# A change to a kernel

A Trainium2 kernel in raw Bass. Each change is traced through the code before it is run; then its result is given, and at the end why.

## The inputs

From the reference program:

~~~python
kernel_name = 'mk_cond_resid_d2_seqx_r8_57bb48'
~~~

The reference program's inputs, by name, type and shape:

~~~text
x: float32 [128, 32, 128]
cond_8: float32 [128, 8]
L0_cond_W_base: float32 [128, 128]
L0_cond_b_base: float32 [128]
L0_cond_As: float32 [8, 16, 128]
L0_cond_Bs: float32 [8, 128, 16]
L1_cond_skill_gate: float32 [8, 128, 512]
L1_cond_skill_up: float32 [8, 128, 512]
L1_cond_skill_down: float32 [8, 512, 128]
L1_cond_shared_gate: float32 [128, 512]
L1_cond_shared_up: float32 [128, 512]
L1_cond_shared_down: float32 [512, 128]
~~~

## The kernel

This version passes the check below. Parts that the changes do not touch are left out, as marked.

~~~python
from contextlib import ExitStack
import concourse.bass as bass
from concourse import mybir
ALU = mybir.AluOpType
ACT = mybir.ActivationFunctionType
AX = mybir.AxisListType
ET = mybir.EngineType
F16 = mybir.dt.float16
F32 = mybir.dt.float32
I32 = mybir.dt.int32
ABSMAX = bass.bass_isa.ReduceOp.absmax
ds = bass.ds
P = 128
# ... lines 14 to 16 left out
MASKED = -3.0e38
def ceil_div(a, b):
    return -(-a // b)
class Stage:
# ... lines 21 to 27 stand in the diff
        self.hidden_lo = [sem(f"{name}_hidden_lo_{c}") for c in range(chunks)]
        self.down = sem(f"{name}_down")
        self.taken = sem(f"{name}_taken")
def lora_moe_kernel(nc, x, cond, w_base, b_base, lora_a, lora_b, skill_gate, skill_up, skill_down,
                    shared_gate, shared_up, shared_down, out):
    B, S, C = x.shape
    E, R, _ = lora_a.shape
    F = shared_gate.shape[1]
# ... lines 36 to 38 left out
    TILE = 512
    TB = TILE // S
    NT = B * S // TILE
    SUB = TILE // P
    QB = P // S
    CHUNKS = F // P
    XRING = 4
    FIRST = 5
    LATER = NT - FIRST
    GROUP = 12
    GW = GROUP * S
    GQ = GW // P
    BLOCKS = (2 * B + E * (GROUP - 1)) // GROUP
    SLOTS = BLOCKS * GROUP
# ... lines 53 to 59 stand in the diff
            return ctx.enter_context(nc.sbuf_tensor(name, shape, dt))
        def psum(name, shape):
            return ctx.enter_context(nc.psum_tensor(name, shape, F32))
        def sem(name):
            return ctx.enter_context(nc.semaphore(name))
        expert_out = nc.dram_tensor("expert_out", [SLOTS, S, C], F32, kind="Internal").ap()
        ps_gate = psum("ps_gate", [P, 2, TILE])
        ps_up = psum("ps_up", [P, 2, TILE])
        ps_down = psum("ps_down", [P, 2, TILE])
        ps_misc = psum("ps_misc", [P, 2, TILE])
        ps_xt, ps_lora, ps_x1 = ps_gate, ps_up, ps_down
        ident = sb("ident", [P, P], F32)
# ... lines 72 to 80 left out
        quarter = sb("quarter", [P, QB], F32)
        block_slot = sb("block_slot", [1, BLOCKS, E - 1], F32)
# ... lines 83 to 87 left out
        ring = sb("ring", [P, XRING, SUB, C], F32)
        pair = sb("pair", [P, 2, TILE], F32)
        x1t = sb("x1t", [P, B * S], F32)
        x1s = sb("x1s", [P, B, 2, S], F16)
        w32 = sb("w32", [P, 3, E + 1, F], F32)
        w16 = sb("w16", [P, 3, (E + 1) * WSTRIDE], F16)
        base = sb("base", [P, FIRST, TILE], F32)
# ... lines 95 to 97 left out
        tmp_c = sb("tmp_c", [P, 16], F32)
# ... lines 99 to 102 left out
        ends = sb("ends", [P, E], F32)
# ... lines 104 to 109 left out
        dst_i = sb("dst_i", [1, SLOTS], I32)
        src_i = sb("src_i", [1, SLOTS], I32)
        exp_f = sb("exp_f", [1, BLOCKS], F32)
        exp_i = sb("exp_i", [1, BLOCKS], I32)
        slot_w = sb("slot_w", [P, BLOCKS * GQ], F32)
        peak = sb("peak", [P, 2, 4], F32)
        peak_all = sb("peak_all", [P, 2, 4], F32)
# ... lines 117 to 119 left out
        scale = sb("scale", [P, 2, 4], F32)
# ... lines 121 to 123 left out
        y_scale = sb("y_scale", [P, 2], F32)
        y_unit = sb("y_unit", [P, 2], F32)
        act_g = sb("act_g", [P, 2, TILE], F32)
        hid = sb("hid", [P, 2, TILE], F32)
        hid_hi = sb("hid_hi", [P, 2, CHUNKS, TILE], F16)
        hid_lo = sb("hid_lo", [P, 2, CHUNKS, TILE], F16)
        gathered = sb("gathered", [P, 2, GROUP, 2, S], F16)
# ... lines 131 to 136 stand in the diff
        x1_unit = pair
        slot_id = act_g[:, 0, 0:SLOTS]
        land_id = act_g[0:1, 1, 0:SLOTS]
        spare = ring[:].rearrange("p t q c -> p (t q c)")
        row_z, row_a, row_c = (spare[0:1, i * SLOTS:(i + 1) * SLOTS] for i in range(3))
        w_slot = spare[:, 3 * SLOTS:4 * SLOTS]
        cmp_b = spare[0:1, 4 * SLOTS:4 * SLOTS + BLOCKS * (E - 1)].rearrange(
# ... lines 144 to 147 left out
        gate_in, up_in, down_in = sem("gate_in"), sem("up_in"), sem("down_in")
# ... lines 149 to 155 left out
        maps_ready, rows_ps, rows_out, routed = (
            sem("maps_ready"), sem("rows_ps"), sem("rows_out"), sem("routed"))
        xt_ps, xt_out, lora_ps, lora_mixed, x1_ps, x1_out = (
            sem("xt_ps"), sem("xt_out"), sem("lora_ps"), sem("lora_mixed"), sem("x1_ps"),
            sem("x1_out"))
        peaks_a, peaks_b, peaks_all_a, peaks_all_b, scale_a, scale_b = (
            sem("peaks_a"), sem("peaks_b"), sem("peaks_all_a"), sem("peaks_all_b"),
            sem("scale_a"), sem("scale_b"))
        down_squares = sem("down_squares")
        x1_hi, x1_lo = sem("x1_hi"), sem("x1_lo")
# ... lines 166 to 173 stand in the diff
        x_dram = x.rearrange("b s c -> (b s) c").rearrange("(t q p) c -> t p q c", q=SUB, p=P)
        out_dram = out.rearrange("b s c -> (b s) c").rearrange("(t q p) c -> t p q c", q=SUB, p=P)
        rows_dram = expert_out[0:2 * B].rearrange("r s c -> (r s) c").rearrange(
            "(t q p) c -> t p q c", q=SUB, p=P)
        def values(engine, ap, least, most):
            _, v = nc.values_load_multi_w_load_instructions(
# ... lines 180 to 192 stand in the diff
        @block.sync
        def _(sp):
            sp.dma_start(cond_sb[:], cond).then_inc(cond_in, 16)
            sp.dma_start(wb_sb, w_base).then_inc(small_in, 16)
            sp.dma_start(la_sb, lora_a.rearrange("e r c -> (e r) c")).then_inc(small_in, 16)
            sp.dma_start(lb_sb.rearrange("o (e r) -> o e r", e=E), lora_b.rearrange("e o r -> o e r")).then_inc(small_in, 16)
            sp.dma_start(bias[:], b_base.rearrange("(o u) -> o u", u=1)).then_inc(small_in, 16)
            for r in range(XRING):
                sp.dma_start(ring[:, r], x_dram[r]).then_inc(x_in[r], 16)
            with sp.Fori(XRING, NT - XRING + 1, XRING) as t:
                for r in range(XRING):
                    sp.wait_ge(xt_ps, t - XRING + r + 1)
# ... lines 205 to 243 stand in the diff
            pe.wait_ge(consts, 1)
            pe.wait_ge(small_in, 64)
            pe.wait_ge(cond_in, 16)
            pe.transpose(ps_misc[:, 0, 0:P], wb_sb, ident[:])
            pe.transpose(ps_misc[:, 0, P:2 * P], la_sb, ident[:])
            pe.transpose(ps_misc[:, 0, 2 * P:3 * P], lb_sb, ident[:])
            pe.transpose(ps_misc[0:E, 0, 3 * P:4 * P], cond_sb[:], ident[:]).then_inc(small_tr, 1)
# ... lines 251 to 293 left out
            pe.matmul(ps_misc[0:1, 0, 0:SLOTS], b128_h[:], second_h[:], start=False, stop=True)
            pe.matmul(ps_misc[0:1, 1, 0:SLOTS], ones_h[:], below_h[:, 0], start=True, stop=True)
            pe.wait_ge(x1_out, NT)
            pe.matmul(ps_down[:, 1, 0:SLOTS], w_col[:, 0], slot1, start=True, stop=False)
# ... lines 298 to 339 stand in the diff
                return w16[:, kind, a:a + P]
# ... lines 341 to 386 stand in the diff
            def expert_block(k, j):
                par = (stage_b.parity + j) % 2
                first = isinstance(k, int) and k == 0
                if first:
                    now = values(ET.PE, exp_i[0:1, 0:1], 0, (E - 1) * WSTRIDE)[0]
# ... lines 392 to 421 stand in the diff
            act.dma_start(w32[:, 1, SHARED], shared_up).then_inc(shared_in, 16)
            act.dma_start(w32[:, 2, SHARED].rearrange("p (c h) -> p c h", c=CHUNKS),
                          shared_down.rearrange("(c p) h -> p c h", p=P)).then_inc(shared_in, 16)
            act.dma_start(w32[:, 2, 0:E].rearrange("p e (c h) -> p (e c) h", c=CHUNKS),
                          skill_down.rearrange("e (c p) h -> p (e c) h", p=P)).then_inc(down_in, 16)
            act.dma_start(w32[:, 0, 0:E], skill_gate.rearrange("e h i -> h e i")).then_inc(gate_in, 16)
            act.dma_start(w32[:, 1, 0:E], skill_up.rearrange("e h i -> h e i")).then_inc(up_in, 16)
# ... lines 429 to 444 left out
            def x_hi(t):
                split_hi(x1s[:, ds(t * TB, TB), 0], x1t[:, ds(t * TILE, TILE)].rearrange(
                    "p (b s) -> p b s", s=S), scale[:, 0, 0:1], x1_hi)
            def w_hi(kind, e, which, done):
                split_hi(w16[:, kind, ds(e * WSTRIDE, F)], w32[:, kind, ds(e, 1)].rearrange(
                    "p u f -> p (u f)"), scale[:, which, kind + 1:kind + 2], done)
            act.wait_ge(scale_a, 1)
            w_hi(0, SHARED, 0, ws_hi)
            x_hi(0)
# ... lines 454 to 460 stand in the diff
                elif not first:
                    act.wait_ge(st.hidden[CHUNKS + c - 2], k)
                elif prev is not None:
                    act.wait_ge(prev.hidden[CHUNKS + c - 2], prev.n)
                nc.scalar.activation(act_g[:, c % 2, 0:width], ps_gate[:, c % 2, 0:width],
                                     ACT.Gelu_apprx_tanh, scale=g_scale[:, which:which + 1]
                                     ).then_inc(st.gelu[c], 1)
            def hidden_hi(st, prev, k, c, par, width):
                act.wait_ge(st.hidden[c], k + 1)
                if c == 0:
                    if not isinstance(k, int) or k >= 2:
                        act.wait_ge(st.down, k - 1)
                    elif k == 0 and prev is not None:
# ... lines 474 to 510 stand in the diff
            chain = [0]
            def link(ins):
                chain[0] += 1
                ins.then_inc(dve_chain, 1)
                dve.wait_ge(dve_chain, chain[0])
# ... lines 516 to 613 left out
            def x_lo(t):
                b = ds(t * TB, TB)
                dve.wait_ge(x1_hi, t + 1)
                lo(x1s[:, b, 1], x1t[:, ds(t * TILE, TILE)].rearrange("p (b s) -> p b s", s=S),
                   scale[:, 0, 0:1], x1s[:, b, 0], x1_lo)
            def w_lo(kind, e, which, done):
                lo(w16[:, kind, ds(e * WSTRIDE + F, F)],
                   w32[:, kind, ds(e, 1)].rearrange("p u f -> p (u f)"),
                   scale[:, which, kind + 1:kind + 2], w16[:, kind, ds(e * WSTRIDE, F)], done)
            dve.wait_ge(ws_hi, 1)
            w_lo(0, SHARED, 0, ws_lo)
            x_lo(0)
            dve.wait_ge(ws_hi, 2)
            w_lo(1, SHARED, 0, ws_lo)
            dve.wait_ge(ws_hi, 3)
# ... lines 629 to 634 stand in the diff
                    dve.wait_ge(st.hidden_lo[c - 2], k + 1)
                elif not first:
                    dve.wait_ge(st.hidden_hi[CHUNKS + c - 2], k)
                    dve.wait_ge(st.hidden_lo[CHUNKS + c - 2], k)
                v.scalar_tensor_tensor(hid[:, c % 2, 0:width], ps_up[:, c % 2, 0:width],
                                       u_scale[:, which:which + 1], act_g[:, c % 2, 0:width],
                                       ALU.mult, ALU.mult).then_inc(st.hidden[c], 1)
            def hidden_lo(st, k, c, par, width):
                dve.wait_ge(st.hidden_hi[c], k + 1)
                v.tensor_tensor(hid_lo[:, par, c, 0:width], hid[:, c % 2, 0:width],
                                hid_hi[:, par, c, 0:width], ALU.subtract
                                ).then_inc(st.hidden_lo[c], 1)
            def stage_start(prev):
# ... lines 648 to 710 stand in the diff
                    ).then_inc(stage_b.taken, 1)
# ... lines 712 to 738 stand in the diff
            chain = [0]
            def link(ins):
                chain[0] += 1
                ins.then_inc(pool_chain, 1)
                pool.wait_ge(pool_chain, chain[0])
# ... lines 744 to 749 left out
            g.affine_select(out=adapter_rows[:], in_=adapter_rows[:], compare_op=ALU.is_ge, fill=0.0,
                            base=R - 1, pattern=[[-1, P]], channel_multiplier=R).then_inc(consts, 1)
# ... lines 752 to 771 left out
            link(g.affine_select(out=quarter[:], in_=quarter[:], compare_op=ALU.is_ge, fill=0.0,
                                 base=S - 1, pattern=[[S, QB]], channel_multiplier=-1))
# ... lines 774 to 777 left out
            link(g.tensor_scalar(below_h[:, 1], slot_id, pos[:, 1:2], None, ALU.is_gt))
            g.tensor_tensor(taken_h[:], slot1, slot2, ALU.add)
            g.tensor_copy(second_h[:], slot2)
            g.tensor_tensor(below_h[:, 0], below_h[:, 0], below_h[:, 1], ALU.add).then_inc(maps_ready, 1)
# ... lines 782 to 833 stand in the diff
        "L1_cond_shared_up", "L1_cond_shared_down"]
_OUT = ((128, 32, 128), "float32")
def kernel(**inputs):
# ... lines 837 to 852 left out
~~~

## The check

Each version is built for the chip and then run in the instruction-level simulator with its race detector on. The run must end, and the outputs must be finite and agree with the reference within bounds. A version can fail by a data race, a semaphore race, a deadlock, NaN or inf, wrong values, a read of memory that it has not written, or a refusal by the build. The simulator fills memory that was never written with NaN and refuses most reads of bytes that still belong to an earlier tile.

## Change 1, to the kernel above

~~~diff
--- before.py
+++ after.py
@@ -21,7 +21,8 @@
     def __init__(self, sem, name, n, chunks, parity):
         self.n, self.parity = n, parity
         self.last_parity = (parity + n - 1) % 2
-        self.gate_up = [sem(f"{name}_gate_up_{c}") for c in range(chunks)]
+        self.gate = [sem(f"{name}_gate_{c}") for c in range(chunks)]
+        self.up = [sem(f"{name}_up_{c}") for c in range(chunks)]
         self.gelu = [sem(f"{name}_gelu_{c}") for c in range(chunks)]
         self.hidden = [sem(f"{name}_hidden_{c}") for c in range(chunks)]
         self.hidden_hi = [sem(f"{name}_hidden_hi_{c}") for c in range(chunks)]
@@ -53,7 +54,10 @@
     FILLS = ceil_div(B, GROUP)
     LAND = 2 * B
     WSTRIDE = 2 * F
+    SP_SLOTS = GROUP - 2
     SHARED = E
+    FINALS = list(range(FIRST, NT)) + list(range(FIRST))
+    STORES = [FIRST] + list(range(FIRST)) + list(range(FIRST + 1, NT))
     assert FIRST % 2 == 1 and LATER % 2 == 1 and NT % XRING == 0 and GW % P == 0
     with ExitStack() as ctx:
         def sb(name, shape, dt):
@@ -131,6 +135,8 @@
         y_sb = sb("y_sb", [P, 2, GQ, C], F32)
         slot1 = hid[:, 0, 0:SLOTS]
         slot2 = hid[:, 1, 0:SLOTS]
+        back = w32[:].rearrange("p a e f -> p (a e f)")[:, 0:NT * 2 * TILE].rearrange(
+            "p (t h n) -> p t h n", h=2, n=TILE)
         x_scaled = y_sb[:].rearrange("p j q c -> p (j q c)")[:, 0:TILE]
         wb_sb, la_sb, lb_sb = (base[:, 2, i * P:i * P + P] for i in range(3))
         xt, mixed = pair, base[:, 0:2]
@@ -166,8 +172,8 @@
         ws_hi, ws_lo, we_hi, we_lo = sem("ws_hi"), sem("ws_lo"), sem("we_hi"), sem("we_lo")
         x1_unit_a, x1_unit_c = sem("x1_unit_a"), sem("x1_unit_c")
         slots_in, scattered = sem("slots_in"), [sem("scattered_0"), sem("scattered_1")]
-        back_in = [sem("back_in_0"), sem("back_in_1")]
-        back_sum, base_sum, stored = sem("back_sum"), sem("base_sum"), sem("stored")
+        back_in = [sem(f"back_in_{t}") for t in range(NT)]
+        back_sum, finished, stored = sem("back_sum"), sem("finished"), sem("stored")
         stage_a = Stage(sem, "first", FIRST, CHUNKS, 0)
         stage_b = Stage(sem, "block", BLOCKS, CHUNKS, (stage_a.last_parity + 1) % 2)
         stage_c = Stage(sem, "later", LATER, CHUNKS, (stage_b.last_parity + 1) % 2)
@@ -180,13 +186,22 @@
                 ap, engines=[engine], min_val=least, max_val=most,
                 skip_runtime_bounds_check_because="the routing gives values in these bounds")
             return v
-        def steps(e, n, step):
-            step(0, 0)
-            with e.Fori(1, n - 1 if n % 2 else n - 2, 2) as k:
-                step(k, 1)
-                step(k + 1, 0)
-            if n % 2 == 0:
-                step(n - 1, 1)
+        def steps(e, n, step, peel=2):
+            for k in range(peel):
+                step(k, k % 2)
+            turns = (n - peel) // 2
+            with e.Fori(peel, peel + 2 * turns - 1, 2) as k:
+                step(k, 0)
+                step(k + 1, 1)
+            if n % 2:
+                step(n - 1, 0)
+        def scatter(e, engine, k, j, first, count):
+            rows = values(engine, dst_i[0:1, ds(k * GROUP + first, count)], 0, SLOTS - 1)
+            e.wait_ge(stage_b.taken, k + 1)
+            for i in range(count):
+                q, part = divmod(first + i, QB)
+                e.dma_start(expert_out[ds(rows[i], 1)].rearrange("u s c -> (u s) c"),
+                            y_sb[S * part:S * part + S, j, q]).then_inc(scattered[j], 16)
         def share(n, i, of):
             return range(n * i // of, n * (i + 1) // of)
         block = ctx.enter_context(nc.Block())
@@ -205,39 +220,18 @@
                     sp.dma_start(ring[:, r], x_dram[ds(t + r, 1)].rearrange("u p q c -> p (u q) c")
                                  ).then_inc(x_in[r], 16)
             sp.wait_ge(routed, 1)
-            def scatter(k, j):
-                for a in range(0, GROUP, QB):
-                    rows = values(ET.SP, dst_i[0:1, ds(k * GROUP + a, QB)], 0, SLOTS - 1)
-                    if a == 0:
-                        sp.wait_ge(stage_b.taken, k + 1)
-                    for i in range(QB):
-                        sp.dma_start(
-                            expert_out[ds(rows[i], 1)].rearrange("u s c -> (u s) c"),
-                            y_sb[S * i:S * i + S, j, a // QB]).then_inc(scattered[j], 16)
-            steps(sp, BLOCKS, scatter)
+            steps(sp, BLOCKS, lambda k, j: scatter(sp, ET.SP, k, j, 0, SP_SLOTS))
             for j in range(2):
                 sp.wait_ge(scattered[j], 16 * BLOCKS // 2 * GROUP)
-            def fetch(t, j):
-                if 2 <= t < FIRST + 2:
-                    sp.wait_ge(base_sum, t - 1)
-                elif t >= 2:
-                    sp.wait_ge(stored, 16 * (t - 1))
+            for t in FINALS:
                 for h in range(2):
-                    sp.dma_start(ring[:, 2 * j + h],
-                                 rows_dram[h * NT + t]
-                                 ).then_inc(back_in[j], 16)
-            fetch(0, 0)
-            fetch(1, 1)
-            for t in range(NT):
-                if t < FIRST:
-                    sp.wait_ge(base_sum, t + 1)
-                    sp.dma_start(out_dram[t], base[:, t].rearrange("p (q c) -> p q c", q=SUB)
-                                 ).then_inc(stored, 16)
-                else:
-                    sp.wait_ge(stage_c.taken, t - FIRST + 1)
-                    sp.dma_start(out_dram[t], ring[:, 2 * (t % 2)]).then_inc(stored, 16)
-                if t + 2 < NT:
-                    fetch(t + 2, t % 2)
+                    sp.dma_start(back[:, t, h].rearrange("p (q c) -> p q c", q=SUB),
+                                 rows_dram[h * NT + t]).then_inc(back_in[t], 16)
+            for n, t in enumerate(STORES):
+                sp.wait_ge(finished, n + 1)
+                done = base[:, t] if t < FIRST else back[:, t, 0]
+                sp.dma_start(out_dram[t], done.rearrange("p (q c) -> p q c", q=SUB)
+                             ).then_inc(stored, 16)
             sp.wait_ge(stored, 16 * NT)
         @block.tensor
         def _(pe):
@@ -298,42 +292,38 @@
             pe.matmul(ps_down[:, 1, 0:SLOTS], w_col[:, 1], slot2, start=False, stop=True
                       ).then_inc(rows_ps, 1)
             def gate_up(st, prev, k, c, weights, moving):
-                first = isinstance(k, int) and k == 0
-                if c >= 2:
-                    pe.wait_ge(st.hidden[c - 2], k + 1)
-                elif not first:
-                    pe.wait_ge(st.hidden[CHUNKS + c - 2], k)
-                elif prev is not None:
-                    pe.wait_ge(prev.hidden[CHUNKS + c - 2], prev.n)
                 x_hi, x_lo, width = moving
-                for kind, bank in ((0, ps_gate), (1, ps_up)):
+                for kind, bank, reads, last, done in (
+                        (0, ps_gate, st.gelu, prev and prev.gelu, st.gate),
+                        (1, ps_up, st.hidden, prev and prev.hidden, st.up)):
+                    if c >= 2:
+                        pe.wait_ge(reads[c - 2], k + 1)
+                    elif not isinstance(k, int) or k > 0:
+                        pe.wait_ge(reads[CHUNKS + c - 2], k)
+                    elif prev is not None:
+                        pe.wait_ge(last[CHUNKS + c - 2], prev.n)
                     w_hi, w_lo = weights(kind, c * P), weights(kind, F + c * P)
                     o = bank[:, c % 2, 0:width]
                     pe.matmul(o, w_hi, x_hi, start=True, stop=False)
                     pe.matmul(o, w_hi, x_lo, start=False, stop=False)
-                    mm = pe.matmul(o, w_lo, x_hi, start=False, stop=True)
-                mm.then_inc(st.gate_up[c], 1)
-            def down(st, k, par, subs, weights, with_x1, last_sub):
-                if 0 in subs:
-                    for c in range(CHUNKS):
-                        pe.wait_ge(st.hidden_hi[c], k + 1)
-                        pe.wait_ge(st.hidden_lo[c], k + 1)
-                    if with_x1 is not None:
-                        pe.wait_ge(with_x1, k + 1)
-                for q in subs:
+                    pe.matmul(o, w_lo, x_hi, start=False, stop=True).then_inc(done[c], 1)
+            def down(st, k, par, c, weights, subs):
+                pe.wait_ge(st.hidden_hi[c], k + 1)
+                pe.wait_ge(st.hidden_lo[c], k + 1)
+                w_hi = weights(2, c * P)
+                for q in range(subs):
                     o = ps_down[:, par, q * P:q * P + P]
-                    for c in range(CHUNKS):
-                        h_hi = hid_hi[:, par, c, q * P:q * P + P]
-                        h_lo = hid_lo[:, par, c, q * P:q * P + P]
-                        w_hi, w_lo = weights(2, c * P), weights(2, F + c * P)
-                        pe.matmul(o, h_hi, w_hi, start=(c == 0), stop=False)
-                        pe.matmul(o, h_hi, w_lo, start=False, stop=False)
-                        mm = pe.matmul(o, h_lo, w_hi, start=False,
-                                       stop=(c == CHUNKS - 1 and with_x1 is None))
-                    if with_x1 is not None:
-                        mm = pe.matmul(o, x1_unit[:, par, q * P:q * P + P], ident[:],
-                                       start=False, stop=True)
-                if last_sub in subs:
+                    pe.matmul(o, hid_hi[:, par, c, q * P:q * P + P], w_hi,
+                              start=(c == 0 and q == 0), stop=False, skip_group_check=True)
+                    pe.matmul(o, hid_lo[:, par, c, q * P:q * P + P], w_hi,
+                              start=False, stop=False, skip_group_check=True)
+                w_lo = weights(2, F + c * P)
+                last = c == CHUNKS - 1
+                for q in range(subs):
+                    mm = pe.matmul(ps_down[:, par, q * P:q * P + P],
+                                   hid_hi[:, par, c, q * P:q * P + P], w_lo, start=False,
+                                   stop=last and st is stage_b, skip_group_check=True)
+                if last and st is stage_b:
                     mm.then_inc(st.down, 1)
             def shared_weights(kind, at):
                 a = SHARED * WSTRIDE + at
@@ -341,46 +331,31 @@
             def expert_weights(offset):
                 return lambda kind, at: w16[:, kind, at:][:, ds(offset, P)]
             def tile_moving(t):
-                xs = x1s[:, ds(t * TB, TB)]
+                xs = x1s[:, t * TB:t * TB + TB]
                 return xs[:, :, 0], xs[:, :, 1], TILE
             def block_moving(par):
                 return gathered[:, par, :, 0], gathered[:, par, :, 1], GW
-            def shared_down(st, k, par, subs, with_x1):
-                down(st, k, par, subs, shared_weights, with_x1, SUB - 1)
-            def block_down(k, par, subs, offset):
-                st = stage_b
-                weights = expert_weights(offset)
-                for c in range(CHUNKS):
-                    pe.wait_ge(st.hidden_hi[c], k + 1)
-                    pe.wait_ge(st.hidden_lo[c], k + 1)
-                    w_hi = weights(2, c * P)
-                    for q in subs:
-                        o = ps_down[:, par, q * P:q * P + P]
-                        pe.matmul(o, hid_hi[:, par, c, q * P:q * P + P], w_hi,
-                                  start=(c == 0 and q == 0), stop=False, skip_group_check=True)
-                        pe.matmul(o, hid_lo[:, par, c, q * P:q * P + P], w_hi,
-                                  start=False, stop=False, skip_group_check=True)
-                    w_lo = weights(2, F + c * P)
-                    for q in subs:
+            def shared_down(st, k, par, c, x1_ready):
+                down(st, k, par, c, shared_weights, SUB)
+                if c == CHUNKS - 1:
+                    pe.wait_ge(x1_ready, k + 1)
+                    for q in range(SUB):
                         mm = pe.matmul(ps_down[:, par, q * P:q * P + P],
-                                       hid_hi[:, par, c, q * P:q * P + P], w_lo, start=False,
-                                       stop=(c == CHUNKS - 1), skip_group_check=True)
-                mm.then_inc(st.down, 1)
+                                       x1_unit[:, par, q * P:q * P + P], ident[:],
+                                       start=False, stop=True, skip_group_check=True)
+                    mm.then_inc(st.down, 1)
             pe.wait_ge(ws_hi, 3)
             pe.wait_ge(ws_lo, 3)
-            def first_tile(k, j):
-                par = (stage_a.parity + j) % 2
+            for k in range(FIRST):
+                par = (stage_a.parity + k) % 2
                 pe.wait_ge(x1_hi, k + 1)
                 pe.wait_ge(x1_lo, k + 1)
-                m = tile_moving(k)
-                for c in range(CHUNKS):
-                    gate_up(stage_a, None, k, c, shared_weights, m)
-                    if c in (1, 2) and not (isinstance(k, int) and k == 0):
-                        subs = range(SUB // 2) if c == 1 else range(SUB // 2, SUB)
-                        shared_down(stage_a, k - 1, 1 - par, subs, x1_unit_a)
-                if isinstance(k, int):
-                    pe.wait_ge(rows_out, 1)
-            steps(pe, FIRST, first_tile)
+                for c in range(CHUNKS):
+                    gate_up(stage_a, None, k, c, shared_weights, tile_moving(k))
+                    if k == 1 and c == 0:
+                        pe.wait_ge(rows_out, 1)
+                    if k > 0:
+                        shared_down(stage_a, k - 1, 1 - par, c, x1_unit_a)
             pe.wait_ge(we_hi, 3 * E)
             pe.wait_ge(we_lo, 3 * E)
             pe.wait_ge(routed, 1)
@@ -392,30 +367,25 @@
                 else:
                     last, now = values(ET.PE, exp_i[0:1, ds(k - 1, 2)], 0, (E - 1) * WSTRIDE)
                 pe.wait_ge(slots_in, k + 1)
-                m = block_moving(par)
-                for c in range(CHUNKS):
-                    gate_up(stage_b, stage_a, k, c, expert_weights(now), m)
-                    if first and c in (1, 2):
-                        subs = range(SUB // 2) if c == 1 else range(SUB // 2, SUB)
-                        shared_down(stage_a, FIRST - 1, 1 - par, subs, x1_unit_a)
-                    if not first and c == 2:
-                        block_down(k - 1, 1 - par, range(GQ), last)
+                for c in range(CHUNKS):
+                    gate_up(stage_b, stage_a, k, c, expert_weights(now), block_moving(par))
+                    if first:
+                        shared_down(stage_a, FIRST - 1, 1 - par, c, x1_unit_a)
+                    else:
+                        down(stage_b, k - 1, 1 - par, c, expert_weights(last), GQ)
             steps(pe, BLOCKS, expert_block)
-            def later_tile(k, j):
-                par = (stage_c.parity + j) % 2
-                m = tile_moving(k + FIRST)
-                first = isinstance(k, int) and k == 0
-                if first:
-                    last = values(ET.PE, exp_i[0:1, BLOCKS - 1:BLOCKS], 0, (E - 1) * WSTRIDE)[0]
-                for c in range(CHUNKS):
-                    gate_up(stage_c, stage_b, k, c, shared_weights, m)
-                    if first and c == 2:
-                        block_down(BLOCKS - 1, 1 - par, range(GQ), last)
-                    if not first and c in (1, 2):
-                        subs = range(SUB // 2) if c == 1 else range(SUB // 2, SUB)
-                        shared_down(stage_c, k - 1, 1 - par, subs, x1_unit_c)
-            steps(pe, LATER, later_tile)
-            shared_down(stage_c, LATER - 1, stage_c.last_parity, range(SUB), x1_unit_c)
+            last = values(ET.PE, exp_i[0:1, BLOCKS - 1:BLOCKS], 0, (E - 1) * WSTRIDE)[0]
+            for k in range(LATER):
+                par = (stage_c.parity + k) % 2
+                for c in range(CHUNKS):
+                    gate_up(stage_c, stage_b, k, c, shared_weights, tile_moving(k + FIRST))
+                    if k > 0:
+                        shared_down(stage_c, k - 1, 1 - par, c, x1_unit_c)
+                    elif c < 2:
+                        for d in (2 * c, 2 * c + 1):
+                            down(stage_b, BLOCKS - 1, 1 - par, d, expert_weights(last), GQ)
+            for c in range(CHUNKS):
+                shared_down(stage_c, LATER - 1, stage_c.last_parity, c, x1_unit_c)
         @block.scalar
         def _(act):
             act.dma_start(w32[:, 0, SHARED], shared_gate).then_inc(shared_in, 16)
@@ -454,7 +424,7 @@
             w_hi(1, SHARED, 0, ws_hi)
             w_hi(2, SHARED, 0, ws_hi)
             def gelu(st, prev, k, c, width, which):
-                act.wait_ge(st.gate_up[c], k + 1)
+                act.wait_ge(st.gate[c], k + 1)
                 first = isinstance(k, int) and k == 0
                 if c >= 2:
                     act.wait_ge(st.hidden[c - 2], k + 1)
@@ -474,37 +444,49 @@
                         act.wait_ge(prev.down, prev.n - 1)
                 nc.scalar.activation(hid_hi[:, par, c, 0:width], hid[:, c % 2, 0:width], ACT.Copy
                                      ).then_inc(st.hidden_hi[c], 1)
-            def units(st, prev, k, j, width, which):
-                par = (st.parity + j) % 2
-                for c in range(CHUNKS):
-                    gelu(st, prev, k, c, width, which)
+            def x1_in_units(st, k, par, t, done):
+                if k >= 2:
+                    act.wait_ge(st.down, k - 1)
+                nc.scalar.activation(x1_unit[:, par], x1t[:, t * TILE:t * TILE + TILE], ACT.Copy,
+                                     scale=y_unit[:, 0:1]).then_inc(done, 1)
+            UNITS = FIRST * CHUNKS
+            for k in range(FIRST):
+                par = (stage_a.parity + k) % 2
+                for c in range(CHUNKS):
+                    n = k * CHUNKS + c
+                    gelu(stage_a, None, k, c, TILE, 0)
                     if c >= 1:
-                        hidden_hi(st, prev, k, c - 1, par, width)
-                hidden_hi(st, prev, k, CHUNKS - 1, par, width)
-            def x1_in_units(st, prev, k, par, t, done):
-                if not isinstance(k, int) or k >= 2:
-                    act.wait_ge(st.down, k - 1)
-                nc.scalar.activation(x1_unit[:, par], x1t[:, ds(t * TILE, TILE)], ACT.Copy,
-                                     scale=y_unit[:, 0:1]).then_inc(done, 1)
-            def first_tile_start(k, j):
-                units(stage_a, None, k, j, TILE, 0)
-                x1_in_units(stage_a, None, k, (stage_a.parity + j) % 2, k, x1_unit_a)
-            x_hi(1)
-            x_hi(2)
-            for k in range(FIRST):
-                first_tile_start(k, k % 2)
-                x_hi(k + NT - FIRST)
-                if k == 2:
-                    act.wait_ge(scale_b, 1)
-                    act.wait_ge(down_squares, 1)
-                if k >= 2:
-                    for n in share(3 * E, k - 2, FIRST - 2):
-                        w_hi(n % 3, n // 3, 1, we_hi)
-            steps(act, BLOCKS, lambda k, j: units(stage_b, stage_a, k, j, GW, 1))
-            def later_tile(k, j):
-                units(stage_c, stage_b, k, j, TILE, 0)
-                x1_in_units(stage_c, stage_b, k, (stage_c.parity + j) % 2, k + FIRST, x1_unit_c)
-            steps(act, LATER, later_tile)
+                        hidden_hi(stage_a, None, k, c - 1, par, TILE)
+                    if n % 2 == 0 and n // 2 + 1 < NT:
+                        x_hi(n // 2 + 1)
+                    if n == 4:
+                        act.wait_ge(scale_b, 1)
+                        act.wait_ge(down_squares, 1)
+                    if n >= 4:
+                        for i in share(3 * E, n - 4, UNITS - 4):
+                            w_hi(i % 3, i // 3, 1, we_hi)
+                hidden_hi(stage_a, None, k, CHUNKS - 1, par, TILE)
+            def expert_block(k, j):
+                par = (stage_b.parity + j) % 2
+                for c in range(CHUNKS):
+                    gelu(stage_b, stage_a, k, c, GW, 1)
+                    if c >= 1:
+                        hidden_hi(stage_b, stage_a, k, c - 1, par, GW)
+                    if c == 2 and not (isinstance(k, int) and k < 2):
+                        scatter(act, ET.Activation, k - 2, j, SP_SLOTS, GROUP - SP_SLOTS)
+                hidden_hi(stage_b, stage_a, k, CHUNKS - 1, par, GW)
+            steps(act, BLOCKS, expert_block, 4)
+            for k in range(LATER):
+                par = (stage_c.parity + k) % 2
+                x1_in_units(stage_c, k, par, k + FIRST, x1_unit_c)
+                for c in range(CHUNKS):
+                    gelu(stage_c, stage_b, k, c, TILE, 0)
+                    if c >= 1:
+                        hidden_hi(stage_c, stage_b, k, c - 1, par, TILE)
+                    if k == 0 and c in (1, 3):
+                        b = BLOCKS - 2 + c // 2
+                        scatter(act, ET.Activation, b, b % 2, SP_SLOTS, GROUP - SP_SLOTS)
+                hidden_hi(stage_c, stage_b, k, CHUNKS - 1, par, TILE)
         @block.vector
         def _(dve):
             v = nc.vector
@@ -629,6 +611,7 @@
             w_lo(2, SHARED, 0, ws_lo)
             def hidden(st, k, c, width, which):
                 dve.wait_ge(st.gelu[c], k + 1)
+                dve.wait_ge(st.up[c], k + 1)
                 first = isinstance(k, int) and k == 0
                 if c >= 2:
                     dve.wait_ge(st.hidden_hi[c - 2], k + 1)
@@ -648,63 +631,79 @@
                 for c in range(CHUNKS - 2, CHUNKS):
                     dve.wait_ge(prev.hidden_hi[c], prev.n)
                     dve.wait_ge(prev.hidden_lo[c], prev.n)
-            def units(st, k, j, width, which, own_lo, between):
-                par = (st.parity + j) % 2
-                for c in range(CHUNKS):
-                    hidden(st, k, c, width, which)
-                    if c >= 1 and own_lo:
-                        hidden_lo(st, k, c - 1, par, width)
-                    if c == 2 and between is not None:
-                        between()
-                if own_lo:
-                    hidden_lo(st, k, CHUNKS - 1, par, width)
             def take_base(k, par):
                 dve.wait_ge(stage_a.down, k + 1)
                 v.tensor_scalar(base[:, ds(k, 1)].rearrange("p u n -> p (u n)"), ps_down[:, par],
                                 y_scale[:, 0:1], None, ALU.mult).then_inc(stage_a.taken, 1)
-            units(stage_a, 0, 0, TILE, 0, False, lambda: x_lo(1))
-            x_lo(2)
-            dve.wait_ge(down_squares, 1)
-            root = peak[:, 1, 3:4].bitcast(I32)
-            link(v.tensor_scalar(root, tmp_c[:, 15:16].bitcast(I32), 1, None, ALU.arith_shift_right))
-            v.tensor_scalar(root, root, float(127 << 22), None, ALU.add)
-            dve.wait_ge(gate_in, 16)
-            dve.wait_ge(up_in, 16)
-            v.tensor_reduce(peak[:, 1, 2:3], w32[:, 1, 0:E].rearrange("p e f -> p (e f)"), AX.X,
-                            ALU.max, apply_absolute_value=True)
-            v.tensor_reduce(peak[:, 1, 1:2], w32[:, 0, 0:E].rearrange("p e f -> p (e f)"), AX.X,
-                            ALU.max, apply_absolute_value=True)
-            v.tensor_copy(peak[:, 1, 0:1], peak_all[:, 0, 0:1]).then_inc(peaks_b, 1)
-            units(stage_a, 1, 1, TILE, 0, False, lambda: take_base(0, stage_a.parity))
-            dve.wait_ge(maps_ready, 1)
-            dve.wait_ge(rows_out, 1)
-            link(v.tensor_scalar(row_c, row_z, 512.0, None, ALU.add))
-            link(v.scalar_tensor_tensor(row_c, row_z, 0.0, row_c, ALU.is_lt, ALU.mult))
-            link(v.scalar_tensor_tensor(row_a, row_z, 0.0, row_a, ALU.is_ge, ALU.mult))
-            link(v.tensor_tensor(dst_i[:], row_c, row_a, ALU.add))
-            link(v.tensor_scalar(src_i[:], dst_i[:], B - 1, None, ALU.bitwise_and))
-            link(v.tensor_tensor(cmp_b, block_slot[:], ends[0:1, 0:E - 1].rearrange(
-                "p (u e) -> p u e", u=1).broadcast_to([1, BLOCKS, E - 1]), ALU.is_ge))
-            link(v.tensor_reduce(exp_f[:], cmp_b, AX.X, ALU.add))
-            link(v.tensor_scalar(exp_i[:], exp_f[:], float(WSTRIDE), None, ALU.mult))
-            dve.wait_ge(peaks_all_b, 1)
-            scales(1, scale_b)
-            link(v.tensor_tensor(
-                w_slot.rearrange("p (n j) -> p n j", j=QB), w_slot.rearrange("p (n j) -> p n j", j=QB),
-                quarter[:].rearrange("p (u j) -> p u j", u=1).broadcast_to([P, BLOCKS * GQ, QB]),
-                ALU.mult))
-            link(v.tensor_reduce(slot_w[:], w_slot.rearrange("p (n j) -> p n j", j=QB), AX.X, ALU.add))
-            v.tensor_scalar(slot_w[:], slot_w[:], y_scale[:, 1:2], None, ALU.mult).then_inc(routed, 1)
-            for k in range(2, FIRST):
+            def x1_in_units(k, par):
+                if k >= 2:
+                    dve.wait_ge(stage_a.down, k - 1)
+                v.tensor_scalar(x1_unit[:, par], x1t[:, k * TILE:k * TILE + TILE], y_unit[:, 0:1],
+                                None, ALU.mult).then_inc(x1_unit_a, 1)
+            def experts_peaks():
+                dve.wait_ge(down_squares, 1)
+                root = peak[:, 1, 3:4].bitcast(I32)
+                link(v.tensor_scalar(root, tmp_c[:, 15:16].bitcast(I32), 1, None,
+                                     ALU.arith_shift_right))
+                v.tensor_scalar(root, root, float(127 << 22), None, ALU.add)
+                dve.wait_ge(gate_in, 16)
+                dve.wait_ge(up_in, 16)
+                for kind in (1, 0):
+                    v.tensor_reduce(peak[:, 1, kind + 1:kind + 2],
+                                    w32[:, kind, 0:E].rearrange("p e f -> p (e f)"), AX.X,
+                                    ALU.max, apply_absolute_value=True)
+                v.tensor_copy(peak[:, 1, 0:1], peak_all[:, 0, 0:1]).then_inc(peaks_b, 1)
+            def slot_tables():
+                link(v.tensor_scalar(row_c, row_z, 512.0, None, ALU.add))
+                link(v.scalar_tensor_tensor(row_c, row_z, 0.0, row_c, ALU.is_lt, ALU.mult))
+                link(v.scalar_tensor_tensor(row_a, row_z, 0.0, row_a, ALU.is_ge, ALU.mult))
+                link(v.tensor_tensor(dst_i[:], row_c, row_a, ALU.add))
+                link(v.tensor_scalar(src_i[:], dst_i[:], B - 1, None, ALU.bitwise_and))
+            def block_tables():
+                link(v.tensor_tensor(cmp_b, block_slot[:], ends[0:1, 0:E - 1].rearrange(
+                    "p (u e) -> p u e", u=1).broadcast_to([1, BLOCKS, E - 1]), ALU.is_ge))
+                link(v.tensor_reduce(exp_f[:], cmp_b, AX.X, ALU.add))
+                link(v.tensor_scalar(exp_i[:], exp_f[:], float(WSTRIDE), None, ALU.mult))
+                link(v.tensor_tensor(
+                    w_slot.rearrange("p (n j) -> p n j", j=QB),
+                    w_slot.rearrange("p (n j) -> p n j", j=QB),
+                    quarter[:].rearrange("p (u j) -> p u j", u=1).broadcast_to([P, BLOCKS * GQ, QB]),
+                    ALU.mult))
+                link(v.tensor_reduce(slot_w[:], w_slot.rearrange("p (n j) -> p n j", j=QB), AX.X,
+                                     ALU.add))
+                v.tensor_scalar(slot_w[:], slot_w[:], y_scale[:, 1:2], None, ALU.mult
+                                ).then_inc(routed, 1)
+            UNITS = FIRST * CHUNKS
+            for k in range(FIRST):
                 par = (stage_a.parity + k) % 2
-                units(stage_a, k, k % 2, TILE, 0, False, lambda: take_base(k - 1, 1 - par))
-                mine = share(3 * E, k - 2, FIRST - 2)
-                dve.wait_ge(we_hi, mine.stop)
-                for n in mine:
-                    w_lo(n % 3, n // 3, 1, we_lo)
+                for c in range(CHUNKS):
+                    n = k * CHUNKS + c
+                    hidden(stage_a, k, c, TILE, 0)
+                    if n == 0:
+                        experts_peaks()
+                    if n == 1:
+                        x_lo(1)
+                        dve.wait_ge(peaks_all_b, 1)
+                        scales(1, scale_b)
+                    if n == 2:
+                        dve.wait_ge(maps_ready, 1)
+                        slot_tables()
+                    if n == 3:
+                        x_lo(2)
+                        block_tables()
+                    if c == 0 and k >= 2:
+                        take_base(k - 2, par)
+                    if c == 1:
+                        x1_in_units(k, par)
+                    if n >= 5:
+                        mine = share(3 * E, n - 5, UNITS - 5)
+                        dve.wait_ge(we_hi, mine.stop)
+                        for i in mine:
+                            w_lo(i % 3, i // 3, 1, we_lo)
             def take_block(k, j, par):
                 dve.wait_ge(stage_b.down, k + 1)
-                dve.wait_ge(scattered[j], (k - j) * (8 * GROUP))
+                if not isinstance(k, int) or k >= 2:
+                    dve.wait_ge(scattered[j], (k - j) * (8 * GROUP))
                 v.tensor_tensor(y_sb[:, j], ps_down[:, par, 0:GW].rearrange(
                     "p (q c) -> p q c", q=GQ), slot_w[:, ds(k * GQ, GQ)].rearrange(
                         "p (q u) -> p q u", u=1).broadcast_to([P, GQ, C]), ALU.mult
@@ -712,27 +711,41 @@
             stage_start(stage_a)
             def expert_block(k, j):
                 par = (stage_b.parity + j) % 2
-                if isinstance(k, int) and k == 0:
-                    between = lambda: take_base(FIRST - 1, 1 - par)
-                else:
-                    between = lambda: take_block(k - 1, 1 - j, 1 - par)
-                units(stage_b, k, j, GW, 1, True, between)
-            steps(dve, BLOCKS, expert_block)
+                for c in range(CHUNKS):
+                    hidden(stage_b, k, c, GW, 1)
+                    if c >= 1:
+                        hidden_lo(stage_b, k, c - 1, par, GW)
+                    elif isinstance(k, int) and k < 2:
+                        take_base(FIRST - 2 + k, par)
+                    else:
+                        take_block(k - 2, j, par)
+                hidden_lo(stage_b, k, CHUNKS - 1, par, GW)
+            steps(dve, BLOCKS, expert_block, 4)
             def take_out(k, par):
                 dve.wait_ge(stage_c.down, k + 1)
                 dve.wait_ge(back_sum, k + 1)
-                tile = ring[:, 2 * ((FIRST + k) % 2)].rearrange("p q c -> p (q c)")
+                tile = back[:, FIRST + k, 0]
                 v.scalar_tensor_tensor(tile, ps_down[:, par], y_scale[:, 0:1], tile, ALU.mult,
-                                       ALU.add).then_inc(stage_c.taken, 1)
+                                       ALU.add).then_inc(finished, 1)
             stage_start(stage_b)
             for k in range(LATER):
                 par = (stage_c.parity + k) % 2
-                if k == 0:
-                    between = lambda: take_block(BLOCKS - 1, (BLOCKS - 1) % 2, 1 - par)
-                else:
-                    between = lambda: take_out(k - 1, 1 - par)
-                units(stage_c, k, k % 2, TILE, 0, True, between)
-            take_out(LATER - 1, stage_c.last_parity)
+                for c in range(CHUNKS):
+                    hidden(stage_c, k, c, TILE, 0)
+                    if c >= 1:
+                        hidden_lo(stage_c, k, c - 1, par, TILE)
+                    if k == 0 and c in (0, 2):
+                        b = BLOCKS - 2 + c // 2
+                        take_block(b, b % 2, (stage_b.parity + b) % 2)
+                    if k >= 2 and c == 1:
+                        take_out(k - 2, par)
+                hidden_lo(stage_c, k, CHUNKS - 1, par, TILE)
+            for t in range(FIRST):
+                dve.wait_ge(back_sum, LATER + t + 1)
+                v.tensor_tensor(base[:, t], base[:, t], back[:, t, 0], ALU.add
+                                ).then_inc(finished, 1)
+            for k in range(LATER - 2, LATER):
+                take_out(k, (stage_c.parity + k) % 2)
         @block.gpsimd
         def _(pool):
             g = nc.gpsimd
@@ -782,52 +795,55 @@
             pool.wait_ge(peaks_a, NT + 2)
             g.partition_all_reduce(peak_all[:, 0], peak[:, 0], P, ABSMAX).then_inc(peaks_all_a, 1)
             pool.wait_ge(scale_a, 1)
+            UNITS = FIRST * CHUNKS
+            XLO_UNITS = (3, 5, 7, 9, 11)
+            def x_lo(t):
+                pool.wait_ge(x1_lo, t)
+                link(g.tensor_tensor(x_scaled, x1t[:, t * TILE:t * TILE + TILE],
+                                     scale[:, 0, 0:1].broadcast_to([P, TILE]), ALU.mult))
+                pool.wait_ge(x1_hi, t + 1)
+                b = slice(t * TB, t * TB + TB)
+                g.tensor_tensor(x1s[:, b, 1], x_scaled.rearrange("p (b s) -> p b s", s=S),
+                                x1s[:, b, 0], ALU.subtract).then_inc(x1_lo, 1)
+            def gather(k, par, first, count):
+                src = values(ET.Pool, src_i[0:1, ds(k * GROUP + first, count)], 0, B - 1)
+                for i in range(count):
+                    cp = g.tensor_copy(
+                        gathered[:, par, first + i].rearrange("p h s -> p (h s)"),
+                        x1s[:, ds(src[i], 1)].rearrange("p u h s -> p (u h s)"))
+                if first + count == GROUP:
+                    cp.then_inc(slots_in, 1)
             for k in range(FIRST):
                 par = (stage_a.parity + k) % 2
-                t = k + NT - FIRST
-                for c in range(CHUNKS):
+                for c in range(CHUNKS):
+                    n = k * CHUNKS + c
                     pool.wait_ge(stage_a.hidden_hi[c], k + 1)
                     g.tensor_tensor(hid_lo[:, par, c], hid[:, c % 2], hid_hi[:, par, c], ALU.subtract
                                     ).then_inc(stage_a.hidden_lo[c], 1)
-                    if c == 0:
-                        link(g.tensor_tensor(x_scaled, x1t[:, t * TILE:t * TILE + TILE],
-                                             scale[:, 0, 0:1].broadcast_to([P, TILE]), ALU.mult))
-                    if c == 1:
-                        pool.wait_ge(x1_hi, t + 1)
-                        pool.wait_ge(x1_lo, t)
-                        b = slice(t * TB, t * TB + TB)
-                        g.tensor_tensor(x1s[:, b, 1], x_scaled.rearrange("p (b s) -> p b s", s=S),
-                                        x1s[:, b, 0], ALU.subtract).then_inc(x1_lo, 1)
-                if k == 1:
-                    pool.wait_ge(peaks_b, 1)
-                    g.partition_all_reduce(peak_all[:, 1], peak[:, 1], P, ABSMAX
-                                           ).then_inc(peaks_all_b, 1)
-            pool.wait_ge(routed, 1)
-            pool.wait_ge(x1_lo, NT)
-            pool.wait_ge(x1_hi, NT)
-            def gather(k, j):
-                par = (stage_b.parity + j) % 2
+                    if n == 0:
+                        pool.wait_ge(peaks_b, 1)
+                        g.partition_all_reduce(peak_all[:, 1], peak[:, 1], P, ABSMAX
+                                               ).then_inc(peaks_all_b, 1)
+                    if n in XLO_UNITS:
+                        x_lo(3 + XLO_UNITS.index(n))
+                    if n == UNITS - 4:
+                        pool.wait_ge(routed, 1)
+                        pool.wait_ge(x1_hi, NT)
+                        pool.wait_ge(x1_lo, NT)
+                    if UNITS - 4 <= n < UNITS - 1:
+                        a = (n - UNITS + 4) * QB
+                        gather(0, stage_b.parity, a, QB)
+            def gather_block(k, j):
+                if isinstance(k, int) and k == 0:
+                    return
                 if not isinstance(k, int) or k >= 2:
-                    pool.wait_ge(stage_b.gate_up[CHUNKS - 1], k - 1)
-                for a in range(0, GROUP, QB):
-                    src = values(ET.Pool, src_i[0:1, ds(k * GROUP + a, QB)], 0, B - 1)
-                    for i in range(QB):
-                        cp = g.tensor_copy(
-                            gathered[:, par, a + i].rearrange("p h s -> p (h s)"),
-                            x1s[:, ds(src[i], 1)].rearrange("p u h s -> p (u h s)"))
-                cp.then_inc(slots_in, 1)
-            steps(pool, BLOCKS, gather)
-            def sums(t, j):
-                pool.wait_ge(back_in[j], (t - j + 2) * 16)
-                y0, y1 = (ring[:, 2 * j + h].rearrange("p q c -> p (q c)") for h in range(2))
-                if t < FIRST:
-                    link(g.tensor_tensor(y0, y0, y1, ALU.add))
-                    g.tensor_tensor(base[:, t], base[:, t], y0, ALU.add).then_inc(base_sum, 1)
-                else:
-                    g.tensor_tensor(y0, y0, y1, ALU.add).then_inc(back_sum, 1)
-            pool.wait_ge(stage_a.taken, FIRST)
-            for t in range(NT):
-                sums(t, t % 2)
+                    pool.wait_ge(stage_b.up[CHUNKS - 1], k - 1)
+                gather(k, (stage_b.parity + j) % 2, 0, GROUP)
+            steps(pool, BLOCKS, gather_block)
+            for t in FINALS:
+                pool.wait_ge(back_in[t], 2 * 16)
+                g.tensor_tensor(back[:, t, 0], back[:, t, 0], back[:, t, 1], ALU.add
+                                ).then_inc(back_sum, 1)
     return nc
 _INS = ["x", "cond_8", "L0_cond_W_base", "L0_cond_b_base", "L0_cond_As", "L0_cond_Bs",
         "L1_cond_skill_gate", "L1_cond_skill_up", "L1_cond_skill_down", "L1_cond_shared_gate",
~~~

### Trace

1. Diff, in order.
 - `Stage`: `gate_up` splits into `gate` and `up`.
 - New `SP_SLOTS`, `FINALS`, `STORES`; `back` is a view over `w32`; `back_in` has one semaphore per tile; `finished` replaces `base_sum` and, for stores, `stage_c.taken`.
 - `steps` gains `peel`; `scatter` is shared by SP (10 slots) and ACT (2 slots).
 - SP: fetches go through `back`, and stores read `base` for t < FIRST and `back` for the rest.
 - PE: `gate_up` waits per bank; `down` runs chunk by chunk, one tile late, on `ps_down`.
 - ACT: x_hi and w_hi are spread over units; two scatters per block; `x1_unit` only for stage c.
 - DVE: peaks and tables move into tile 0; `take_*` moves to two tiles late.
 - Pool: `x_lo`, `gather` and the sums move.

2. Numbers. S=32 and B=128 give TB=16, NT=8, SUB=4, QB=4, GQ=3, LATER=3. `for d in (2 * c, 2 * c + 1)` with c<2 fits CHUNKS=4, so F=512. With E=8 (from `cond_8`), BLOCKS=344//12=28 and SLOTS=336. Parities: stage a starts at 0 and ends at 0; b starts at 1 and ends at 0; c starts at 1 and ends at 1.

3. Loop trips. `steps(…, 28)` with peel 2 runs 0, 1, then pairs 2..27. With peel 4 it runs 0..3, then pairs 4..27. Each covers 28 blocks once, with j = k%2.

4. `back` over `w32`: needed are 8·2·512=8192 elements of 3·9·512=13824. Could a fetch overwrite weights still being split? SP first waits `scattered[j]` ≥ 16·14·12=2688 for both j. Those scatters follow `stage_b.taken`, then `stage_b.down`, which PE reaches only after `we_hi` and `we_lo` at 24. That chain orders every `w32` read first.

5. Scatter counts. ACT handles `k - 2` for k=2..27, so blocks 0..25, and tile 0 of stage c adds 26 (c=1) and 27 (c=3). Each parity gets 14·(10+2) DMAs, 2688. Can `take_block` be met by wrong increments? Block 2, j=0 waits 2·96=192, exactly the twelve DMAs of block 0; block 26 waits 2496, thirteen blocks. Block k's own scatters need `taken` ≥ k+1, which comes later, so only the intended increments can be present.

6. Was the removed `dve.wait_ge(rows_out, 1)` needed before `slot_tables`? The rows come out of PSUM, so ACT or DVE does it, and it lies in left-out lines of either engine, all ahead of the stage code. If ACT, `gelu(0,0)` follows it in that FIFO and DVE has waited on `st.gelu[c]`. If DVE, the `link` waits in `experts_peaks` come after it. Either way the rows are complete at n=2. PE keeps its own wait before the first `shared_down`.

7. Possible cycles in tile 0. DVE n=0 gives `peaks_b`; Pool n=0 needs only `hidden_hi[0]` ≥ 1 and `peaks_b` ≥ 1 and then gives `peaks_all_b`; DVE n=1 takes it and gives `scale_b`; ACT asks at n=4. No cycle. For w_lo, DVE at n needs 24(n-4)/15 splits while ACT has made 24(n-3)/16 through n: at n=5, 1 against 3; at n=11, 11 against 12; at n=19, 24 against 24. ACT does its share before anything that needs DVE's later work.

8. x splits. ACT makes x_hi(1..7) at n=0,2,…,12. Pool's `x_lo(7)` at n=11 needs ACT n=12, that is `gelu(3,0)`, which needs PE `gate(3,0)` and `hidden[2]` ≥ 3. `hidden_lo(2,3)` is already issued at n=11 before `x_lo`, so ACT can proceed. `x1_lo` has DVE increments 1..3; Pool waits `x1_lo` ≥ t before t=3, so the writers take turns. That wait also covers the reuse of `x_scaled`.

9. PSUM reuse of gate and up. PE overwrites `ps_gate` after `reads=st.gelu` and `ps_up` after `st.hidden`; each bank's reader is the one waited on. Stage changes use `prev.n` with chunk 2 or 3.

10. `ps_down` in stage a. `take_base(k-2)` sits after `hidden(k,0)`. `down(k)` into that bank runs in PE tile k+1 after `gate_up(k+1,0)`, whose up half waits `hidden[2]` ≥ k+1. `hidden(k,2)` follows the take in DVE's FIFO. Example k=2: bank 0 is taken before hidden(2,2), then PE tile 3 writes. Ordered.

11. `ps_down` in stage b. Block k's `take_block(k-2)` is at c=0; PE block k+1 writes that bank after the same `hidden[2]` wait. Blocks 0 and 1 take base tiles 3 (bank 1) and 4 (bank 0), matching parity. At the change to c, block 26 (bank 1) is taken at c=0 and block 27 (bank 0) at c=2. Tile 0's down writes bank 1 after `gate_up(1,0)` waited `hidden[2]` ≥ 1, past the c=0 take. Tile 1's down writes bank 0 in tile 2. Ordered.

12. `ps_down` in stage c, last tile. DVE k=2, par=1, at c=1: `hidden(2,1)`, `hidden_lo(2,0)`, and only then `take_out(0, 1)`, which reads `ps_down[:, 1]`. PE's last downs, `shared_down(stage_c, LATER - 1, stage_c.last_parity, c, …)`, write bank 1 with `start=(c == 0 and q == 0)`. Is there a `gate_up(3,0)` in front, as in step 10? No: the tile loop has ended. What PE has waited on instead:
 - `gate_up(2,2)`: `gelu[0]`, `hidden[0]` ≥ 3.
 - `gate_up(2,3)`: `gelu[1]`, `hidden[1]` ≥ 3.
 - `shared_down(1)`, c=3: `hidden_hi[3]`, `hidden_lo[3]` ≥ 2 and `x1_unit_c` ≥ 2.
 - final c=0: `hidden_hi[0]`, `hidden_lo[0]` ≥ 3.

 The latest DVE increment among them is `hidden_lo(2,0)`, issued immediately before `take_out(0)`. The wait that would cover it, `hidden_lo[1]` ≥ 3, comes only at c=1, after the c=0 matmuls have written.

13. Does any other path order them? `take_out` additionally waits `back_sum` ≥ 1, which hangs on the scatters, fetches and Pool's sum; PE never waits on `finished` or `back_sum`. Its read can therefore be held back while PE has everything it needs. The opposite order is not forced either, since `take_out` needs only `stage_c.down` ≥ 1. The old code took tile k-1 inside tile k at c=2 and had both earlier takes covered. The Trainium skill's PSUM page states that a TensorE write and a VectorE read on one bank and quadrant at once is a collision that hardware neither arbitrates nor stalls.

14. The rest. `STORES` = 5, 0..4, 6, 7 matches DVE's order take_out(0), five base sums, take_out(1), take_out(2). `back_sum` indices LATER+t+1 match `FINALS`. `take_out(1)` reads bank 0, which nothing overwrites later. Stage-c `x1_unit` at k=2 waits `down` ≥ 1. Gathers 4+4+4 give one `slots_in`; `up[3]` ≥ k-1 guards `gathered` reuse.

15. Weighing: counts, aliases and wait chains close, except bank 1 of `ps_down` at the end of stage c. There tile 2's first down matmul and `take_out(0)`'s read have no order between them on any path. A race detector should be expected to report a data race in PSUM.

Verdict before the run: it fails with a data race (chance of passing: 6 in 100).

### Result

The version failed with a data race.

~~~text
PsumBankConflict: PSUM bank conflict (core 0): PE WRITE(ps_down) and the earlier DVE READ(ps_down) both use PSUM bank 5, partitions 0-31, and nothing orders them: the earlier instruction is DVE instruction #436 and engine PE is only synchronized with DVE instructions through #435.
Prior Instruction I-3392 : DVE TensorScalarPtr wait:S[back_sum]>=1 out=[dt.float32@w32_set+5120:[[13824, 128], [1, 512]]] in=[dt.float32@ps_down_set+512:[[1024, 128], [1, 512]], dt.float32@y_scale_set:[[2, 128], [1, 1]], dt.float32@w32_set+5120:[[13824, 128], [1, 512]]] op0=AluOpType.mult reverse0=False op1=AluOpType.add reverse1=False apply_transpose=False is_tensor_scalar_addr=False is_scalar_tensor_tensor=True is_tensor_tensor_scan=False negate_second_output=False  update:S[finished]++1
Current Instruction I-2162 :  PE Matmult wait:S[later_hidden_lo_0]>=3 out=[dt.float32@ps_down_set+512:[[1024, 128], [1, 128]]] in=[dt.float16@w16_set+26624:[[27648, 128], [1, 128]], dt.float16@hid_hi_set+2048:[[4096, 128], [1, 128]]] start_tensor_calc=True stop_tensor_calc=False tile_size=(128, 128) tile_position=(0, 0) 
~~~

## Trying a fix

Steps 12 and 13 found this fault: DVE #436 is `take_out(0, 1)` (`back_sum` at 1, bank 5), and PE, synchronized through #435, starts tile 2's down after `later_hidden_lo_0` at 3. PE must wait for the `finished` increment carried by that very read.

~~~diff
--- before.py
+++ after.py
@@ -385,4 +385,5 @@
                         for d in (2 * c, 2 * c + 1):
                             down(stage_b, BLOCKS - 1, 1 - par, d, expert_weights(last), GQ)
+            pe.wait_ge(finished, 1)
             for c in range(CHUNKS):
                 shared_down(stage_c, LATER - 1, stage_c.last_parity, c, x1_unit_c)
~~~

The first increment of `finished` belongs to `take_out(0)`, so its read is complete before the final matmuls write bank 5. It needs only `stage_c.down` at 1 and `back_sum` at 1, neither of which hangs on those matmuls, so no cycle arises. All increments of `finished` come in DVE order, so later ones do not race. Left over is a fault in the final fetches, sums or stores that this stop hid; those counts and orders appear to close. Chance of passing: 92 in 100.

The patched version passed the check.

The run confirms that the wait orders the pair and brings no deadlock or semaphore race in the simulator; the patched version was not run on a chip. The patch cures the fault: the final down can no longer start while `take_out(0)` still waits on `back_sum`, and every cure that leaves the final down's writes and `take_out(0)`'s read on bank 1 must forbid that, since bank 1 holds tile 0's result until then. "PE must wait for the `finished` increment" is too strong: `stage_c.hidden_lo[1]` at `LATER`, waited on before the c=0 matmuls, would also cover the take.

## Why change 1 failed

Different engines need an order per PSUM bank and quadrant, by the message and the Trainium skill's PSUM page. Before the change, tile 0 was taken in DVE's tile 1, and the last down waited for all four `hidden_lo` of tile 2 before its first matmul. By that page, if the two accesses overlap in time, a chip raises a collision and the read can return wrong data. If PE ran first, tile 0's result would be lost, so the output on a chip could be wrong.

The trace in hindsight. The forecast was right. Steps 12 and 13 decided it, and both hold: the first named the uncovered read and write, the second excluded `back_sum` and `finished` as an order in the failing version. Step 2 took E=8 from `cond_8`; the printed row of 13824 elements, 3·9·512, confirms it with F=512. Step 6 rested on left-out lines for who increments `rows_out` and where; the result does not test that placement, though the patched version passes with the same DVE code and without that wait.

To carry over. When the consumer of a double-buffered PSUM bank is moved one tile later, recheck the drain after the last loop trip: the wait that protected reuse may belong to a next-tile step that no longer exists there.
